# A change to a kernel

A Trainium2 kernel in raw Bass. Each change is traced through the code before it is run; then its result is given, and at the end why.

## The inputs

From the reference program:

~~~python
kernel_name = 'mk_gnn_preln_d4_gnn_r8_e872c0'
~~~

The reference program's inputs, by name, type and shape:

~~~text
x: float32 [12500, 64]
src: int32 [400000]
dst: int32 [400000]
edge_attr_32: float32 [400000, 32]
L0_gnn_W1: float32 [128, 64]
L0_gnn_b1: float32 [64]
L0_gnn_W2: float32 [64, 64]
L0_gnn_b2: float32 [64]
L1_gnn_W1_l: float32 [64, 128]
L1_gnn_b1: float32 [128]
L1_gnn_W1_r: float32 [64, 128]
L1_gnn_W2_l: float32 [128, 64]
L1_gnn_b2: float32 [64]
L1_gnn_W2_r: float32 [128, 64]
L2_gnn_W1: float32 [96, 128]
L2_gnn_b1: float32 [128]
L2_gnn_W2: float32 [128, 64]
L2_gnn_b2: float32 [64]
L2_gnn_W3: float32 [128, 128]
L2_gnn_b3: float32 [128]
L2_gnn_W4: float32 [128, 64]
L2_gnn_b4: float32 [64]
~~~

## The kernel

This version passes the check below. Parts that the changes do not touch are left out, as marked.

~~~python
import numpy as np
import concourse.bass as bass
from concourse import mybir
from contextlib import ExitStack
F32 = mybir.dt.float32
BF16 = mybir.dt.bfloat16
I32 = mybir.dt.int32
I16 = mybir.dt.int16
U8 = mybir.dt.uint8
F16 = mybir.dt.float16
ALU = mybir.AluOpType
ACT = mybir.ActivationFunctionType
AX = mybir.AxisListType.X
PART = 128
NODES, D = 12500, 64
EDGES, DE = 400000, 32
HID = 128
TILES = EDGES // PART
# ... lines 19 to 21 left out
SLOT = 4
SLOTS = 4
UNROLL = SLOT * SLOTS
ITERS = -(-(TILES + BLOCKS - 1) // UNROLL)
STEPS = ITERS * UNROLL
# ... lines 27 to 29 left out
MAP_CHUNKS = MAPPED // PART
STEP_COLS = MAPPED + UNROLL
# ... lines 32 to 48 left out
GROUPS = (ITERS * SLOTS + SLOTS) * SLOT_G
# ... lines 50 to 66 left out
ADJ_BLOCKS = ITERS * SLOTS * SLOT_G * GROUP // PART
# ... lines 68 to 71 left out
def gnn_kernel(nc, A, out):
    ctx = ExitStack()
    with ctx:
# ... lines 75 to 80 left out
        def S(name):
            if name not in sems:
                sems[name] = ctx.enter_context(nc.semaphore(name))
            return sems[name]
# ... lines 85 to 88 left out
        scan_table = dram("scan_table", (ITERS * SLOTS // 2, PART, 2 * SLOT * D))
# ... lines 90 to 92 left out
        r_table = dram("r_table", (NODES_PAD, HID))
# ... lines 94 to 105 left out
        tile_row = sb("tile_row", [1, STEP_COLS], I16)
# ... lines 107 to 118 left out
        rows = sb("rows", [PART, SLOTS, SLOT, HID])
# ... lines 120 to 123 left out
        w1_cat = sb("w1_cat", [2 * D, HID])
        w2_cat = sb("w2_cat", [HID, 2 * D])
        b1_col = sb("b1_col", [HID, 1])
        b2_row = sb("b2_row", [PART, D])
        w_r = sb("w_r", [D + 1, HID])
        w_e = sb("w_e", [SLOT * DE, HID])
        w_agg = sb("w_agg", [HID, D])
        b_agg = sb("b_agg", [D + 1, D])
        w3_h = sb("w3_h", [D + 1, HID])
        w_fold = sb("w_fold", [HID, HID])
        w3_a = sb("w3_a", [D, HID])
        b3_col = sb("b3_col", [HID, 1])
        w4 = sb("w4", [HID, D])
# ... lines 137 to 144 left out
        rows0 = rows[:, :, :, :].rearrange("p s k f -> p (s k f)").rearrange("p (n k f) -> p n k f", n=DEPTH, f=D)
        ps = ctx.enter_context(nc.psum_tensor("ps", [PART, 8, 512], F32))
# ... lines 147 to 150 left out
        def code_bufs(a):
# ... lines 152 to 154 left out
            return dict(hot=codes[:, 0:GROUP_CHUNKS * PART], low=codes[:, GROUP_CHUNKS * PART:2 * GROUP_CHUNKS * PART],
# ... lines 156 to 161 left out
        def adj_bufs(a):
            return dict(oh_hot=a("oh_hot", [PART, 2, SLOT_G, HOT], BF16), oh_low=a("oh_low", [PART, 2, SLOT_G, PART], BF16))
        def prep_bufs(a):
# ... lines 165 to 167 left out
            halves = big[:, 0:MAP_CHUNKS * PART].bitcast(I16).rearrange("p (k c e) -> p k c e", k=2, e=PART)
            return dict(ends=big[:, 0:2 * TILES].bitcast(I32).rearrange("p (k t) -> p k t", k=2), st_idx=a("st_idx", [PART, 2, MAP_CHUNKS], I16),
# ... lines 170 to 178 left out
                        foldT=a("foldT", [D, PART + D + 1]), rel16=halves[:, 0, :, :], mask16=halves[:, 1, :, :].bitcast(BF16),
# ... lines 180 to 182 left out
        def l0_bufs(a):
            part = PARTS_G * (PART + BLOCKS)
            return dict(hc=a("hc0", [PART, 2, CH, D]), qst=a("qst", [PART, 2, CH, D]), pres=a("pres", [PART, CH, D]),
                        hT=big[0:D + 1, part:part + 2 * CH_N].rearrange("p (b f) -> p b f", b=2))
        def ring_bufs(a):
            return dict(adj=a("ring", [PART, 4, HALF_B, PART], BF16))
        def l0_loop_bufs(a):
            pairs = lambda n, bufs: big[:, n * PAIRS_E:(n + bufs) * PAIRS_E].rearrange("p (b e) -> p b e", b=bufs)
            rel = a("rel_row", [PART, 2, 2, SLOT_E], I16)
            over = rel[:, :, :, :].rearrange("p b n e -> p (b n e)")[:, 0:2 * CH * D].bitcast(F32)
            return dict(rel=rel, mask=a("mask_row", [PART, DEPTH, PAIRS_E], BF16), over=over.rearrange("p (g f) -> p g f", f=D),
                        ohT=a("ohT", [PART, 2, SLOT_E], BF16), carry=a("carry", [PART, D]),
                        joined=pairs(0, 2), pre=pairs(2, 2), scan=pairs(4, 2), scanT=pairs(6, SLOTS))
        def sum_bufs(a):
            return dict(oh=a("oh_sum", [PART, SLOTS, SLOT, PART]))
        def l1_bufs(a):
            return dict(cat=a("cat1", [PART, CH, 2 * D]), catT=a("catT", [PART, CH_N]), h1T=a("h1T", [PART, CH_N]),
                        zst=a("zst", [PART, CH, D]), spare=a("zspare", [PART, CH, D]))
        rows_w = rows[:, :, :, :].rearrange("p s k f -> p (s k f)")
        PAIR = dict(cat=rows_w[:, 0:2 * PART].rearrange("p (b f) -> p b f", b=2), catT=rows_w[:, 2 * PART:4 * PART],
                    h1T=rows_w[:, 4 * PART:6 * PART], sums=rows_w[:, 6 * PART:6 * PART + 2 * (D + 1)].rearrange("p (b f) -> p b f", b=2),
                    inv=rows_w[:, 7 * PART + 16:7 * PART + 18],
                    spare=rows_w[:, 8 * PART:8 * PART + CH * D].rearrange("p (g f) -> p g f", f=D), z=squares)
        TURN = dict(hc=rows_w[:, 0:PART].rearrange("p (b f) -> p b f", b=2), hT=rows_w[0:D + 1, PART:3 * PART],
                    rst=rows_w[:, 3 * PART:5 * PART].rearrange("p (b f) -> p b f", b=2),
                    sums=rows_w[:, 5 * PART:6 * PART].rearrange("p (b f) -> p b f", b=2),
                    cen=rows_w[:, 6 * PART:7 * PART].rearrange("p (b f) -> p b f", b=2),
                    squares=rows_w[:, 12 * PART:13 * PART].rearrange("p (b f) -> p b f", b=2),
                    norm=rows_w[:, 13 * PART:13 * PART + 8].rearrange("p (k b) -> p k b", b=2))
# ... lines 212 to 219 stand in the diff
                        spare=a("pieces_spare", [PART, CH, D]), norm=a("norm", [PART, 2, 4, CH]))
        with ExitStack() as l0_stack:
            kept = lambda name, shape, dt=F32: sb(name, shape, dt, l0_stack)
            GRP = code_bufs(kept)
            MP, L0 = stage(lambda a: (prep_bufs(a), l0_bufs(a)))
            ADJ = adj_bufs(kept)
            L0E = stage(l0_loop_bufs)
        SUM, L1, L2R, RING = (stage(m) for m in (sum_bufs, l1_bufs, l2_pre_bufs, ring_bufs))
        L2E, L2P = stage(lambda a: (l2_loop_bufs(a), l2_post_bufs(a)))
        L3 = dict(sums=rows[:, 0, 0, :].rearrange("p (b f) -> p b f", b=2))
        def bad_groups(eng):
            eng.wait_ge(S("bad_known"), 1)
            _, (bad,) = nc.values_load_multi_w_load_instructions(bad_row[0:1, 0:1], engines=[eng.engine], min_val=0,
                                                                 max_val=GROUPS)
            return bad
        block = ctx.enter_context(nc.Block())
        NORMS = ("l0", "l1a", "l2", "l3")
        DENSE = {"l1a": 0, "l1b": 1, "l3": 2}
        def finish(sp):
            sp.wait_ge(S("result"), 1)
            sp.dma_start(out[0:(BLOCKS - 1) * PART, :].rearrange(blocked, p=PART), x_sb[:, 0:BLOCKS - 1, :]
# ... lines 241 to 244 left out
        def _(sp):
            sp.dma_start(MP["ends"][:, :, :], A["tile_ends"].unsqueeze(0).to_broadcast([PART, 2, TILES])).then_inc(S("ends_spread"), 16)
            sp.dma_start(MP["first"][:, :], A["grains"]).then_inc(S("grains_loaded"), 16)
            sp.dma_start(x_sb[:, 0:BLOCKS - 1, :],
                         A["x"][0:(BLOCKS - 1) * PART, :].rearrange(blocked, p=PART)).then_inc(S("x_loaded"), 16)
            sp.wait_ge(S("x_zeroed"), 1)
            sp.dma_start(x_sb[0:LAST_ROWS, BLOCKS - 1, :], A["x"][(BLOCKS - 1) * PART:, :]).then_inc(S("x_loaded"), 16)
            for name, dst_ap in (("L1_gnn_W1_l", w1_cat[0:D, :]),
                                 ("L1_gnn_W1_r", w1_cat[D:2 * D, :]), ("L1_gnn_W2_l", w2_cat[:, 0:D]),
                                 ("L1_gnn_W2_r", w2_cat[:, D:2 * D]), ("L2_gnn_W2", w_agg[:, :]), ("L2_gnn_W4", w4[:, :])):
                sp.dma_start(dst_ap, A[name]).then_inc(S("weights"), 16)
            row = lambda name: A[name].rearrange("(o f) -> o f", o=1)
            column = lambda name: A[name].rearrange("(f o) -> f o", o=1)
            W1 = A["L0_gnn_W1"]
# ... lines 259 to 263 left out
            sp.dma_start(w_r[0:D, :], A["L2_gnn_W1"][0:D, :]).then_inc(S("weights"), 16)
            sp.dma_start(w_r[D:D + 1, :], row("L2_gnn_b1")).then_inc(S("weights"), 16)
            for k in range(SLOT):
                sp.dma_start(w_e[k * DE:(k + 1) * DE, :], A["L2_gnn_W1"][D:D + DE, :]).then_inc(S("weights"), 16)
            sp.dma_start(w3_h[0:D, :], A["L2_gnn_W3"][0:D, :]).then_inc(S("weights"), 16)
            sp.dma_start(w3_a[:, :], A["L2_gnn_W3"][D:2 * D, :]).then_inc(S("weights"), 16)
# ... lines 270 to 274 left out
            for h in range(2):
                sp.dma_start(w_msg[h * D:(h + 1) * D, h * D:(h + 1) * D], A["L0_gnn_W2"]).then_inc(S("weights"), 16)
            sp.wait_ge(S("steps_mapped"), 1)
            sp.dma_start(step_rows[0:1, :], tile_row[:, 0:MAPPED]).then_inc(S("steps_stored"), 16)
# ... lines 279 to 282 left out
            with sp.Fori(0, CHUNKS // 2) as i:
# ... lines 284 to 296 left out
            def node_rows(n, b):
                if not isinstance(n, int) or n >= SLOTS:
# ... lines 299 to 302 left out
            def mask_rows(g, q):
                if not isinstance(g, int) or g >= 2:
                    sp.wait_ge(S("l0_scan"), g * SLOTS - SLOTS)
                streams = step_mask[bass.ds(g * UNROLL, UNROLL), :].rearrange("(n h j) e -> h n j e", n=SLOTS, h=2)
# ... lines 307 to 327 left out
            def slot_ahead(b, s, stores=True):
                n = b * DEPTH + (AHEAD + s)
                place = AHEAD + s
                if s % 2 == 0 and (not isinstance(n, int) or n < ITERS * SLOTS + 2):
                    node_rows(n, place // 2 % 2)
                g = b * 2 + (1 + s // SLOTS)
                if s % SLOTS == 0 and (not isinstance(g, int) or g < ITERS):
# ... lines 335 to 338 left out
                if s % 2 and (not isinstance(m, int) or 0 <= m < ITERS * SLOTS):
# ... lines 340 to 342 left out
            with sp.Fori(1, ADJ_BLOCKS - 1) as b:
                for s in range(DEPTH):
                    slot_ahead(b, s)
            for s in range(ITERS * SLOTS + SCAN_LAG - (ADJ_BLOCKS - 1) * DEPTH - AHEAD):
                slot_ahead(ADJ_BLOCKS - 1, s)
            for b in range(2):
                sp.wait_ge(S(f"scan_stored{b}"), 16 * ITERS)
# ... lines 350 to 355 left out
            sp.dma_start(x_sb[:, 0:BLOCKS - 1, :],
                         A["x"][0:(BLOCKS - 1) * PART, :].rearrange(blocked, p=PART)).then_inc(S("x_loaded"), 16)
            sp.wait_ge(S("x_zeroed"), 2)
            sp.dma_start(x_sb[0:LAST_ROWS, BLOCKS - 1, :], A["x"][(BLOCKS - 1) * PART:, :]).then_inc(S("x_loaded"), 16)
            def adjacency_blocks(layer):
# ... lines 361 to 365 left out
                                 adjacency[k % 2][bass.ds(b + k // 2, 1), :, :].rearrange("o p f -> (o p) f")
                                 ).then_inc(S(f"adj_half{k}"), 16)
                for k in range(4):
                    half(0, k, layer != "l1b")
                with sp.Fori(1, HALF_B) as i:
                    for k in range(4):
                        half(i * 2, k, False)
            bad = bad_groups(sp)
            sp.wait_ge(S("sum_nodes"), 1)
            with sp.If(bad == 0):
                adjacency_blocks("l1a")
                adjacency_blocks("l1b")
            with sp.Else():
                sp.dma_start(h1_table.rearrange(blocked, p=PART), h_sb[:, :, :]).then_inc(S("sum_table"), 16)
                with sp.Fori(0, CHUNKS) as c:
                    sp.wait_ge(S("z_staged"), c + 1)
                    sp.dma_start(z_table[bass.ds(c * CH_N, CH_N), :].rearrange(blocked, p=PART), L1["zst"][:, :, :]
                                 ).then_inc(S("z_stored"), 16)
                sp.wait_ge(S("z_stored"), 16 * CHUNKS)
                with sp.Fori(0, CHUNKS) as c:
                    sp.wait_ge(S("r_staged"), c + 1)
                    sp.dma_start(r_table[bass.ds(c * CH_N, CH_N), :].rearrange(blocked, p=PART), L2R["rst"][:, :, :]
# ... lines 388 to 393 stand in the diff
            with sp.Else():
                sp.dma_start(h3_table.rearrange(blocked, p=PART), h_sb[:, :, :]).then_inc(S("sum_table"), 16)
                finish(sp)
        @block.gpsimd
        def _(pool):
            nc.gpsimd.memset(x_sb[:, BLOCKS - 1, :], 0.0).then_inc(S("x_zeroed"), 1)
            nc.gpsimd.iota(iota_f[:, :], [[1, PART]], base=0, channel_multiplier=0,
                           allow_small_or_imprecise_dtypes=True).then_inc(S("iotas"), 1)
            nc.gpsimd.iota(iota_p[:, :], [[0, 1]], base=0, channel_multiplier=1,
                           allow_small_or_imprecise_dtypes=True).then_inc(S("iotas"), 1)
            nc.gpsimd.iota(iota_hot[:, :], [[CODE, BLOCKS], [1, GROUP]], base=0, channel_multiplier=0,
                           allow_small_or_imprecise_dtypes=True).then_inc(S("iotas"), 1)
            pool.wait_ge(S("map_idx"), 1)
            for c in range(MAP_CHUNKS):
                nc.gpsimd.indirect_dma_start(out=GRP["got"][:, c, :], out_offset=None, in_=A["tile_table"],
                                             in_offset=bass.IndirectOffsetOnAxis(MP["cur"][:, c:c + 1], 0)).then_inc(S("map_got"), 16)
            def gathers0():
                with pool.Fori(0, ADJ_BLOCKS) as b:
                    for s in range(DEPTH):
                        pool.wait_ge(S("l0_idx"), b * DEPTH + (s + 1))
                        pool.sem_inc(S("pool_begun"), 1)
                        if s == 0:
                            nc.gpsimd.indirect_dma_start(out=GRP["near_got"][:, :], out_offset=None, in_=A["dst"].rearrange("(t e) -> t e", e=GRAINS),
# ... lines 417 to 422 left out
            def gathers(layer, table, width, turn=0):
                ready = turn * (ITERS + 1) * SLOTS
                with pool.Fori(0, ITERS) as i:
                    for s in range(SLOTS):
                        pool.wait_ge(S(f"{layer}_idx"), i * SLOTS + (ready + s + 1))
                        pool.sem_inc(S("pool_begun"), 1)
                        for k in range(SLOT):
                            nc.gpsimd.indirect_dma_start(
                                out=rows[:, s, k, 0:width], out_offset=None, in_=table,
# ... lines 432 to 434 left out
            for t in range(GROUP_BATCHES):
                if t >= BATCH:
                    pool.wait_ge(S("group_rows"), t - BATCH + 1)
                for c in range(t * BATCH, min((t + 1) * BATCH, REAL_CHUNKS)):
                    nc.gpsimd.indirect_dma_start(out=MP["win"][:, c, :, :].rearrange("p k e -> p (k e)"), out_offset=None, in_=A["windows"],
# ... lines 440 to 444 left out
            for b in range(2):
                pool.wait_ge(S(f"scan_stored{b}"), 16 * ITERS)
# ... lines 447 to 462 left out
            pool.wait_ge(S("r_ready"), 2)
            gathers("l2", r_table, HID)
# ... lines 465 to 468 left out
        def _(act):
            def indices(layer, i, s):
                nc.scalar.copy(idx[:, s, :], src_st[:, bass.ds(i * UNROLL + s * SLOT, SLOT)]).then_inc(S(f"{layer}_idx"), 1)
# ... lines 472 to 477 left out
            def q_chunk(c, b):
# ... lines 479 to 481 left out
                if not isinstance(c, int):
# ... lines 483 to 487 left out
            with act.Fori(1, CHUNKS // 2) as i:
# ... lines 489 to 491 left out
            for part in (slice(0, MAP_FIRST), slice(MAP_FIRST, MAP_CHUNKS)):
                sources = GRP["got"][:, part, 0:PART]
                nc.scalar.copy(sources.bitcast(F32), sources).then_inc(S("map_src"), 1)
            for t in range(MAP_BATCHES):
                act.wait_ge(S("map_turned"), t + 1)
                width = min(BATCH, MAP_CHUNKS - t * BATCH) * PART
                cols = slice(t * BATCH * PART, t * BATCH * PART + width)
                nc.scalar.copy(src_st[:, cols], ps[:, 2 * (t % 2), 0:width])
                nc.scalar.copy(rel_st[:, cols], ps[:, 2 * (t % 2) + 1, 0:width]).then_inc(S("map_done"), 1)
            for t in range(GROUP_BATCHES):
                act.wait_ge(S("group_turned"), t + 1)
                width = min(BATCH, REAL_CHUNKS - t * BATCH) * PART
                cols = slice(t * BATCH * PART, t * BATCH * PART + width)
# ... lines 505 to 512 left out
            def relu0(m, s):
                act.wait_ge(S("l0_preT"), m + 1)
                if not isinstance(m, int) or m >= 2:
                    act.wait_ge(S("l0_msg"), m - 1)
                nc.scalar.activation(L0E["pre"][:, s % 2, :], ps[:, 1, 0:PAIRS_E], ACT.Relu).then_inc(S("l0_relu"), 1)
            def turned0(m, s, done):
                act.wait_ge(S("l0_turn"), m + 1)
                if not isinstance(m, int) or m >= SLOTS:
                    act.wait_ge(S(f"scan_stored{s // 2 % 2}"), done * 16)
                nc.scalar.copy(L0E["scanT"][:, s % SLOTS, :], ps[:, 1, PAIRS_E:]).then_inc(S("l0_turned"), 1)
            def slot0(b, s):
# ... lines 524 to 529 left out
                if not isinstance(n, int) or n >= 2:
                    turned0(n - 2, (s - 2) % SLOTS, b * 2 + (s - 2) // SLOTS)
            def indices0(b, s):
                if s == 0:
                    if not isinstance(b, int) or b:
# ... lines 535 to 543 left out
            with act.Fori(2, ADJ_BLOCKS) as b:
# ... lines 545 to 547 left out
            for m in range(ITERS * SLOTS - 2, ITERS * SLOTS):
                turned0(m, m % SLOTS, m // SLOTS)
            def sums(layer):
                used = DENSE[layer] * ITERS * SLOTS
                for s in range(SLOTS):
                    indices("sum", 0, s)
                with act.Fori(0, ITERS) as i:
# ... lines 555 to 557 left out
            def source_pair(m):
# ... lines 559 to 564 left out
                if not isinstance(m, int):
                    act.wait_ge(S("r_stored"), m * 16)
                nc.scalar.copy(TURN["rst"], ps[:, 3, 0:2 * HID].rearrange("p (b f) -> p b f", b=2)).then_inc(S("r_staged"), 1)
# ... lines 568 to 572 left out
            with act.If(bad == 0):
                with act.Fori(0, HALF_B) as m:
# ... lines 575 to 579 left out
                with act.Fori(1, HALF_B) as m:
                    source_pair(m)
                act.wait_ge(S("r_stored"), 16 * HALF_B)
                act.sem_inc(S("r_ready"), 1)
            with act.Else():
                sums("l1a")
                with act.Fori(0, CHUNKS) as c:
                    act.wait_ge(S("l1_cat"), c + 1)
                    nc.scalar.copy(L1["catT"][:, :], ps[:, 0:2, :].rearrange("p b f -> p (b f)")[:, 0:CH_N]).then_inc(S("l1_catT"), 1)
                    act.wait_ge(S("l1_hid"), c + 1)
                    for b in range(2):
                        ins = nc.scalar.activation(L1["h1T"][:, b * CH_N // 2:(b + 1) * CH_N // 2], ps[:, 2 + b, 0:CH_N // 2],
                                                   ACT.Relu, bias=b1_col[:, :])
                    ins.then_inc(S("l1_h1T"), 1)
                    act.wait_ge(S("l1_zy"), c + 1)
                    nc.scalar.copy(L1["zst"][:, :, :], ps[:, 4:6, :].rearrange("p b (g f) -> p (b g) f", f=2 * D)[:, 0:CH, 0:D]
                                   ).then_inc(S("z_staged"), 1)
                    act.wait_ge(S("z_stored"), c * 16 + 16)
                sums("l1b")
                standard_deviation("l2")
                with act.Fori(0, CHUNKS) as c:
                    act.wait_ge(S("l2_hT"), c + 1)
                    nc.scalar.copy(L2R["hT"][0:D, :], ps[0:D, 0:2, :].rearrange("p b f -> p (b f)")[:, 0:CH_N]).then_inc(S("l2_hT_out"), 1)
                    act.wait_ge(S("l2_r"), c + 1)
                    nc.scalar.copy(L2R["rst"][:, :, :], ps[:, 2:4, :].rearrange("p b (g f) -> p (b g) f", f=HID)[:, 0:CH, :]
                                   ).then_inc(S("r_staged"), 1)
                    act.wait_ge(S("r_stored"), c * 16 + 16)
            def attributes(i, s):
                _, tiles = nc.values_load_multi_w_load_instructions(
# ... lines 609 to 633 stand in the diff
                act.wait_ge(S("l3_variance"), n + 1)
                nc.scalar.activation(L2P["norm"][:, n % 2, 2, :], L2P["norm"][:, n % 2, 1, :], ACT.Sqrt, bias=eps_t[:, :],
                                     scale=1.0 / D).then_inc(S("l3_deviation"), 1)
            for n in range(CHUNKS):
                act.wait_ge(S("l2_mT"), n + 1)
                nc.scalar.copy(L2P["mT"][:, :], ps[:, 0:2, :].rearrange("p b f -> p (b f)")[:, 0:CH_N])
                nc.scalar.copy(L2P["hT"][:, :], ps[0:D + 1, 2:4, :].rearrange("p b f -> p (b f)")[:, 0:CH_N]).then_inc(S("l2_mT_out"), 1)
                act.wait_ge(S("l2_g"), n + 1)
                nc.scalar.activation(L2P["gT"][:, :].rearrange("p (b f) -> p b f", b=2), ps[:, 4:6, 0:CH_N // 2], ACT.Relu,
                                     bias=b3_col[:, :]).then_inc(S("l2_gT"), 1)
                if n >= 2:
                    deviation3(n - 2)
            for n in range(CHUNKS - 2, CHUNKS):
                deviation3(n)
            with act.If(bad == 0):
                with act.Fori(0, HALF_B - 1) as i:
                    act.wait_ge(S("l3_x"), i + 1)
                    nc.scalar.dma_start(out[bass.ds(i * (2 * PART), 2 * PART), :].rearrange(blocked, p=PART),
                                        x_sb[:, bass.ds(i * 2, 2), :]).then_inc(S("out_stored"), 16)
                act.wait_ge(S("l3_x"), HALF_B)
                nc.scalar.dma_start(out[(BLOCKS - 2) * PART:(BLOCKS - 1) * PART, :], x_sb[:, BLOCKS - 2, :]).then_inc(S("out_stored"), 16)
                nc.scalar.dma_start(out[(BLOCKS - 1) * PART:, :], x_sb[0:LAST_ROWS, BLOCKS - 1, :]).then_inc(S("out_stored"), 16)
# ... lines 656 to 659 left out
        def _(dve):
# ... lines 661 to 699 left out
            link(vec.tensor_scalar(junk[:, 0:TILES], MP["ends"][:, 0, :], MP["cols"][:, 1:2], 0.0, ALU.is_lt, ALU.add,
                                   accum_out=MP["cols"][:, 2:3]))
            link(vec.tensor_scalar(junk[:, TILES:2 * TILES], MP["ends"][:, 1, :], MP["cols"][:, 0:1], 0.0, ALU.is_lt, ALU.add,
# ... lines 703 to 715 left out
            for m in range(MAP_MMS):
                cols = slice(m * MAP_COLS, (m + 1) * MAP_COLS)
                dve.wait_ge(S("steps_summed"), m + 1)
                link(vec.tensor_tensor(junk[0:1, 0:MAP_COLS], ps[0:1, 2 * (m % 2), 0:MAP_COLS], iota_v[0:1, cols], ALU.add))
                vec.tensor_scalar(tile_row[:, cols], junk[0:1, 0:MAP_COLS], float(TILES - 1), None, ALU.min)
# ... lines 721 to 751 left out
            def blocks_of(i, s):
                _, got = nc.values_load_multi_w_load_instructions(
                    block_row[:, bass.ds(i * UNROLL + s * SLOT, SLOT)], engines=[dve.engine], min_val=0, max_val=BLOCKS,
                    skip_runtime_bounds_check_because="block_row is clamped to BLOCKS when it is made")
                return got
            def one_hot(out_ap, source, i, s):
                for k in range(SLOT):
                    ins = vec.tensor_scalar(out_ap[:, k, :], iota_f[:, :], source[:, bass.ds(i * UNROLL + s * SLOT + k, 1)],
                                            None, ALU.is_equal)
                return ins
            def add_up(layer, width, i, s, bank, m):
                got = blocks_of(i, s)
                for k in range(SLOT):
                    target = acc(width)[:, bass.ds(got[k], 1), :].rearrange("p o f -> p (o f)")
                    vec.tensor_tensor(target, target, bank[:, k * width:(k + 1) * width], ALU.add).then_inc(S(f"{layer}_added"), 1)
                    dve.wait_ge(S(f"{layer}_added"), m * SLOT + k + 1)
# ... lines 768 to 776 left out
            def q_ahead(c, b):
                if not isinstance(c, int) or c >= 2:
# ... lines 779 to 801 left out
            with dve.Fori(1, CHUNKS // 2) as i:
# ... lines 803 to 809 left out
            link(vec.tensor_tensor_scan(MP["before"][:, 1:], MP["ones"][:, 0:BLOCKS], ps[:, 6, 0:BLOCKS], 0.0, ALU.mult, ALU.add))
# ... lines 811 to 818 left out
            for part in (slice(0, MAP_FIRST), slice(MAP_FIRST, MAP_CHUNKS)):
# ... lines 820 to 828 left out
            for t in range(GROUP_BATCHES):
                count = min(BATCH, REAL_CHUNKS - t * BATCH)
                chunks = slice(t * BATCH, t * BATCH + count)
# ... lines 832 to 846 left out
                if t == 2:
                    dve.wait_ge(S("folded"), 2)
                    vec.tensor_copy(w_fold[:, :], ps[:, 0, 0:HID])
                    link(vec.tensor_tensor(w3_h[:, :], w3_h[:, :], ps[0:D + 1, 0, HID:2 * HID], ALU.add))
# ... lines 851 to 859 left out
            def ohT0(n, s, i):
                dve.wait_ge(S(f"l0_rel{s // 2}"), i * 16 + 16)
                if not isinstance(n, int) or n >= 2:
                    dve.wait_ge(S("l0_pre"), n - 1)
                vec.tensor_scalar(L0E["ohT"][:, s % 2, :], L0E["rel"][:, s // 2, s % 2, :], iota_p[:, :], None, ALU.is_equal).then_inc(S("l0_ohT"), 1)
            def join0(n, s, b):
                dve.wait_ge(S(f"l0_rows{s}"), b * (16 * SLOT) + 16 * SLOT)
                dve.wait_ge(S("l0_pre"), n + 1)
                if not isinstance(n, int) or n >= 2:
                    dve.wait_ge(S("l0_preT"), n - 1)
                vec.tensor_tensor(L0E["joined"][:, s % 2, :].rearrange("p (j h f) -> p h j f", j=SLOT // 2, h=2),
                                  ps[:, 0, 0:SLOT * D].rearrange("p (h j f) -> p h j f", h=2, f=D),
                                  rows0[:, s, :, :].rearrange("p (h j) f -> p h j f", h=2), ALU.add).then_inc(S("l0_joined"), 1)
            def scan0(m, s, b):
                dve.wait_ge(S("l0_msg"), m + 1)
                dve.wait_ge(S(f"l0_mask{s // SLOTS}"), b * 32 + 32)
                if not isinstance(m, int) or m >= 2:
                    dve.wait_ge(S("l0_turn"), m - 1)
                if not isinstance(m, int) or m >= 1:
# ... lines 879 to 886 left out
            def low0(b, s):
                n1 = b * DEPTH + s + 1
                if not isinstance(n1, int) or n1 >= 2:
# ... lines 890 to 893 left out
            def slot0(b, s):
# ... lines 895 to 898 left out
                if not isinstance(m, int) or m >= 0:
# ... lines 900 to 909 left out
            with dve.Fori(1, ADJ_BLOCKS - 1) as b:
# ... lines 911 to 947 left out
            with dve.Fori(ADJ_BLOCKS - 1, ADJ_BLOCKS) as b:
                for s in range(DEPTH):
                    slot0(b, s)
            scan0(ITERS * SLOTS - 1, DEPTH - 1, ADJ_BLOCKS - 1)
# ... lines 952 to 973 left out
            with dve.Fori(0, CHUNKS // 2) as i:
                for b in range(2):
                    add_maxima(i * 2 + b, b, i)
            def sums(layer, width):
                done = DENSE[layer] * ITERS * SLOTS
                clear("sum", width, DENSE[layer])
                for s in range(SLOTS):
                    one_hot(SUM["oh"][:, s, :, :], rel_st, 0, s).then_inc(S("sum_oh"), 1)
                with dve.Fori(0, ITERS) as i:
                    for s in range(SLOTS):
                        dve.wait_ge(S("sum_sum"), i * SLOTS + (done + s + 1))
                        add_up("sum", width, i, s, ps[:, s, :], i * SLOTS + (done + s))
                        one_hot(SUM["oh"][:, s, :, :], rel_st, i + 1, s).then_inc(S("sum_oh"), 1)
# ... lines 987 to 996 left out
            def block_sums(layer, width):
                with dve.Fori(0, HALF_B) as i:
# ... lines 999 to 1010 left out
            pieces_of(D + 1, slice(0, BLOCKS), h_sb[:, :, :], squares, 0)
            link(vec.memset(rows[:, :, :, D:D + 1], 1.0))
            dve.sem_inc(S("sum_nodes"), 1)
            def node_pair(i):
                pair = bass.ds(i * 2, 2)
                if not isinstance(i, int):
# ... lines 1017 to 1069 left out
            with dve.If(bad == 0):
                node_pair(0)
                with dve.Fori(1, HALF_B) as i:
# ... lines 1073 to 1076 left out
                with dve.Fori(0, CHUNKS) as c:
# ... lines 1078 to 1081 left out
                with dve.Fori(1, HALF_B) as i:
                    update_pair(i)
                dve.sem_inc(S("r_ready"), 1)
            with dve.Else():
# ... lines 1086 to 1092 left out
                with dve.Fori(0, CHUNKS) as c:
# ... lines 1094 to 1111 left out
                        lambda: vec.tensor_reduce(small[:, 0, :], x_sb[:, :, :], AX, ALU.add),
                        lambda: vec.tensor_scalar(small[:, 0, :], small[:, 0, :], 1.0 / D, None, ALU.mult),
                        lambda: vec.tensor_tensor(h_sb[:, :, :], x_sb[:, :, :], mean, ALU.subtract),
                        lambda: vec.tensor_tensor(squares, h_sb[:, :, :], h_sb[:, :, :], ALU.mult))):
                    step().then_inc(S("l2_pair"), 1)
                    dve.wait_ge(S("l2_pair"), k + 1)
                vec.tensor_reduce(small[:, 1, :], squares, AX, ALU.add).then_inc(S("variance"), 1)
                dve.wait_ge(S("deviation"), NORMS.index("l2") + 1)
                dve.sem_inc(S("dve_begun"), 1)
                vec.reciprocal(small[:, 3, :], small[:, 2, :]).then_inc(S("l2_pair"), 1)
                dve.wait_ge(S("l2_pair"), 8)
                normed(h_sb[:, :, :], 0, BLOCKS).then_inc(S("l2_pair"), 1)
                vec.memset(L2R["hT"][D:D + 1, :], 1.0)
                dve.wait_ge(S("l2_pair"), 9)
                with dve.Fori(0, CHUNKS) as c:
                    vec.tensor_copy(L2R["hc"][:, :, :], h_sb[:, bass.ds(c * CH, CH), :]).then_inc(S("l2_h"), 1)
                    dve.wait_ge(S("l2_hT"), c + 1)
                dve.sem_inc(S("r_ready"), 1)
            clear("l2", HID)
            dve.wait_ge(S("r_ready"), 2)
            for s in range(SLOTS):
                one_hot(L2E["oh"][:, s, :, :], rel_st, 0, s).then_inc(S("l2_oh"), 1)
# ... lines 1134 to 1156 stand in the diff
                if n >= 2:
                    dve.wait_ge(S("l2_mT"), n - 1)
                vec.tensor_tensor(L2P["m"][:, n % 2, :, :], acc(HID)[:, g, :], broadcast(deg_inv[:, g], [PART, CH, HID]), ALU.mult)
                vec.tensor_copy(L2P["hi"][:, n % 2, :, 0:D], h_sb[:, g, :])
                vec.tensor_copy(L2P["hi"][:, n % 2, :, D:D + 1], has_edge[:, g].unsqueeze(2)).then_inc(S("l2_nodes"), 1)
            def update2(n):
                g = order[n]
                x, h, norm = x_sb[:, g, :], h_sb[:, g, :], [L2P["norm"][:, n % 2, k, :] for k in range(4)]
                dve.wait_ge(S("l2_out"), n + 1)
                y = ps[:, 6 + n % 2, 0:CH * D].rearrange("p (g f) -> p g f", f=D)
                link(vec.tensor_tensor(x, x, y, ALU.add))
                dve.sem_inc(S("l2_x"), 1)
                link(vec.tensor_tensor(x, x, b4_row[:, :].unsqueeze(1).to_broadcast([PART, CH, D]), ALU.add))
                link(vec.tensor_reduce(norm[0], x, AX, ALU.add))
                link(vec.tensor_scalar(norm[0], norm[0], 1.0 / D, None, ALU.mult))
                link(vec.tensor_tensor(h, x, broadcast(norm[0], [PART, CH, D]), ALU.subtract))
                link(vec.tensor_tensor(L2P["squares"][:, :, :], h, h, ALU.mult))
                link(vec.tensor_reduce(norm[1], L2P["squares"][:, :, :], AX, ALU.add))
                dve.sem_inc(S("l3_variance"), 1)
            def sources3(n):
                g = order[n]
# ... lines 1178 to 1195 left out
            with dve.If(bad == 0):
                with dve.Fori(0, HALF_B) as i:
# ... lines 1198 to 1211 left out
        def _(pe):
            mm = nc.tensor.matmul
# ... lines 1214 to 1216 left out
            mm(ps[:, 0, 0:1], MP["tri"][:, 0, :], MP["cols"][:, 4:5], start=True, stop=True).then_inc(S("block_summed"), 1)
            pe.wait_ge(S("block_cols"), 2)
            mm(ps[:, 0, 1:2], MP["tri"][:, 1, :], MP["cols"][:, 6:7], start=True, stop=True).then_inc(S("block_summed"), 1)
            pe.wait_ge(S("block_cols"), 3)
            mm(ps[:, 4, 0:BLOCKS], MP["ones"][:, :], MP["diag"][:, 0:BLOCKS], start=True, stop=True).then_inc(S("block_summed"), 1)
            for m in range(MAP_MMS):
                cols = slice(m * MAP_COLS, (m + 1) * MAP_COLS)
                if m >= 2:
                    pe.wait_ge(S("steps_read"), m - 1)
                mm(ps[0:1, 2 * (m % 2), 0:MAP_COLS], MP["cols"][:, 7:8], begun[:, cols], start=True, stop=True)
                mm(ps[0:1, 2 * (m % 2) + 1, 0:MAP_COLS], ones_col, begun[:, cols], start=True, stop=True).then_inc(S("steps_summed"), 1)
            pe.wait_ge(S("steps_read"), MAP_MMS)
            turned = lambda rows_, b0, k: ps[0:rows_, b0 + k // 4, (k % 4) * PART:(k % 4 + 1) * PART]
            def q_chunk(c, b, first=False, last=False):
# ... lines 1231 to 1238 left out
                for n in range(PARTS_G):
                    ins = mm(ps[:, 6, 0:BLOCKS], MP["low_hot"][0:CLERKS, b, n, :], MP["high_hot"][0:CLERKS, b, n, :],
# ... lines 1241 to 1243 left out
                if not isinstance(c, int) or c >= 2:
                    pe.wait_ge(S("l0_piece"), c * 4 - 4)
                    pe.wait_ge(S("q_staged"), c - 1)
                for k in range(CH):
                    ins = mm(turned(PART, 2 + 2 * b, k), L0["hT"][:, b, k * PART:(k + 1) * PART], w_pq[:, :], start=True, stop=True)
# ... lines 1249 to 1251 left out
            with pe.Fori(1, CHUNKS // 2 - 1) as i:
# ... lines 1253 to 1257 left out
            mm(ps[:, 7, 0:BLOCKS], MP["upto"][:, :], MP["hist"][:, :], start=True, stop=False)
            mm(ps[:, 7, 0:BLOCKS], MP["ones"][:, :], MP["before"][:, 0:BLOCKS], start=False, stop=True).then_inc(S("nodes_counted"), 1)
            pe.wait_ge(S("grains_counted"), 2)
            for k, begin in enumerate((1, 2, 0)):
                ins = mm(ps[:, 7, PART:PART + REAL_CHUNKS], MP["odd"][:, k, :],
# ... lines 1263 to 1273 left out
            for t in range(GROUP_BATCHES):
# ... lines 1275 to 1287 left out
                if t == 1:
                    pe.wait_ge(S("fold_turned"), 1)
                    mm(ps[:, 0, 0:HID], MP["foldT"][:, 0:PART], w3_a[:, :], start=True, stop=True)
                    mm(ps[0:D + 1, 0, HID:2 * HID], MP["foldT"][:, PART:], w3_a[:, :], start=True, stop=True).then_inc(S("folded"), 1)
            pe.wait_ge(S("group_done"), GROUP_BATCHES)
            def blocks0(i, s):
                _, got = nc.values_load_multi_w_load_instructions(
                    block_row[:, bass.ds(i * UNROLL + s * SLOT, SLOT)], engines=[pe.engine], min_val=0, max_val=BLOCKS,
                    skip_runtime_bounds_check_because="block_row is clamped to BLOCKS when it is made")
                return got
            def expand0(n, s, got):
                pe.wait_ge(S("l0_ohT"), n + 1)
                if not isinstance(n, int) or n >= 1:
                    pe.wait_ge(S("l0_joined"), n)
                for k in range(SLOT):
                    for piece in range(3):
                        ins = mm(ps[:, 0, k * D:(k + 1) * D], L0E["ohT"][:, s % 2, k * PART:(k + 1) * PART],
# ... lines 1305 to 1307 left out
            def pairs0(m, s, i):
                pe.wait_ge(S("l0_joined"), m + 1)
                if not isinstance(m, int) or m >= 1:
                    pe.wait_ge(S("l0_relu"), m)
                if not isinstance(m, int) or m >= 3:
                    pe.wait_ge(S("l0_turned"), m - 2)
                pe.sem_inc(S("pe_begun"), 1)
                for j in range(SLOT // 2):
                    ins = nc.tensor.transpose(ps[:, 1, j * PART:(j + 1) * PART],
                                              L0E["joined"][:, s % 2, j * PART:(j + 1) * PART], ident[:, :])
                ins.then_inc(S("l0_preT"), 1)
            def msg0(m, s, i):
                pe.wait_ge(S("l0_relu"), m + 1)
                if not isinstance(m, int) or m >= 1:
                    pe.wait_ge(S("l0_scan"), m)
                mm(ps[:, 2, 0:PAIRS_E], w_msg[:, :], L0E["pre"][:, s % 2, :], start=True, stop=True).then_inc(S("l0_msg"), 1)
            def turn0(m, s, related):
                pe.wait_ge(S("l0_scan"), m + 1)
                pe.wait_ge(S("l0_relu"), related)
                if not isinstance(m, int) or m >= 1:
# ... lines 1328 to 1333 left out
            def build0(i, s, pair):
                n = i * SLOTS + s
                pe.wait_ge(S("l0_hot"), n + 1)
                if not isinstance(n, int) or n >= 1:
                    pe.wait_ge(S("l0_evac"), n * 2 - 1 + pair)
                for g in range(pair * HALF_G, (pair + 1) * HALF_G):
                    at = (g % 2) * GROUP_COLS
                    ins = mm(ps[:, 4 + g // 2, at:at + HOT], ADJ["oh_low"][:, s % 2, g, :], ADJ["oh_hot"][:, s % 2, g, :],
                             start=True, stop=True)
                ins.then_inc(S("l0_built"), 1)
            def slot0(i, s):
                n = i * SLOTS + s
                if not isinstance(n, int) or n >= 1:
# ... lines 1347 to 1352 left out
                if not isinstance(n, int) or n >= 2:
# ... lines 1354 to 1357 left out
            with pe.Fori(1, ITERS) as i:
                for s in range(SLOTS):
                    slot0(i, s)
            last = ITERS * SLOTS - 1
            msg0(last, last % SLOTS, ITERS)
            for m in (last - 1, last):
                turn0(m, m % 2, last + 1)
            mm(ps[0:1, 0, 511:512], GRP["sum"][:, :], ones_col, start=True, stop=True).then_inc(S("bad_total"), 1)
            def sums(layer, width):
                turn = DENSE[layer]
                with pe.Fori(0, ITERS) as i:
                    for s in range(SLOTS):
                        pe.wait_ge(S(f"sum_rows{s}"), i * (16 * SLOT) + 16 * SLOT * (turn * ITERS + 1))
                        pe.wait_ge(S("sum_oh"), i * SLOTS + (turn * (ITERS + 1) * SLOTS + s + 1))
                        for k in range(SLOT):
                            ins = mm(ps[:, s, k * width:(k + 1) * width], SUM["oh"][:, s, k, :], rows[:, s, k, 0:width],
                                     start=True, stop=True)
                        ins.then_inc(S("sum_sum"), 1)
            def hidden_turn(m):
                pe.wait_ge(S("l1_nodes"), m + 1)
                if not isinstance(m, int) or m:
# ... lines 1379 to 1382 left out
            def hidden(m):
                pe.wait_ge(S("l1_catT"), m + 1)
                mm(ps[:, 3, 0:2 * PART], w1_cat[:, :], PAIR["catT"], start=True, stop=True).then_inc(S("l1_hid"), 1)
            def hidden_out(m):
                pe.wait_ge(S("l1_h1T"), m + 1)
                if not isinstance(m, int) or m:
                    pe.wait_ge(S("l1_y"), m)
                for k in range(2):
                    ins = mm(turned(PART, 4, k), PAIR["h1T"][:, k * PART:(k + 1) * PART], w2_cat[:, :], start=True, stop=True)
# ... lines 1392 to 1398 left out
            def source_out(m):
                pe.wait_ge(S("l2_hT_out"), m + 1)
                for k in range(2):
                    ins = mm(turned(PART, 3, k), TURN["hT"][:, k * PART:(k + 1) * PART], w_r[:, :], start=True, stop=True)
                ins.then_inc(S("l2_r"), 1)
            def block_sums(layer, width, between=()):
                t = split(width, BLOCKS)
                def half(i, k, first):
# ... lines 1407 to 1409 left out
                    for h in range(HALF_B):
# ... lines 1411 to 1413 left out
                        ins = mm(ps[:, k // 2, 0:3 * width], RING["adj"][:, k, h, :],
# ... lines 1415 to 1419 left out
                with pe.Fori(1, HALF_B) as i:
# ... lines 1421 to 1424 left out
                for work in between:
                    work(HALF_B - 1)
# ... lines 1427 to 1432 left out
            with pe.Else():
                sums("l1a", D + 1)
                pe.wait_ge(S("sum_added"), STEPS)
                with pe.Fori(0, CHUNKS) as c:
# ... lines 1437 to 1441 left out
                    for b in range(2):
                        ins = mm(ps[:, 2 + b, 0:CH_N // 2], w1_cat[:, :], L1["catT"][:, b * CH_N // 2:(b + 1) * CH_N // 2],
                                 start=True, stop=True)
                    ins.then_inc(S("l1_hid"), 1)
                    pe.wait_ge(S("l1_h1T"), c + 1)
                    for k in range(CH):
                        ins = mm(turned(PART, 4, k), L1["h1T"][:, k * PART:(k + 1) * PART], w2_cat[:, :], start=True, stop=True)
                    ins.then_inc(S("l1_zy"), 1)
                pe.wait_ge(S("z_staged"), CHUNKS)
                pe.wait_ge(S("sum_nodes"), 2)
                sums("l1b", D)
                pe.wait_ge(S("sum_added"), 2 * STEPS)
                with pe.Fori(0, CHUNKS) as c:
                    pe.wait_ge(S("l2_h"), c + 1)
                    pe.sem_inc(S("pe_begun"), 1)
                    for k in range(CH):
                        ins = nc.tensor.transpose(turned(D, 0, k), L2R["hc"][:, k, :], ident[:, :])
                    ins.then_inc(S("l2_hT"), 1)
                    pe.wait_ge(S("l2_hT_out"), c + 1)
                    for k in range(CH):
                        ins = mm(turned(PART, 2, k), L2R["hT"][:, k * PART:(k + 1) * PART], w_r[:, :], start=True, stop=True)
                    ins.then_inc(S("l2_r"), 1)
# ... lines 1464 to 1497 stand in the diff
                pe.wait_ge(S("l2_nodes"), n + 1)
                if n >= 1:
                    pe.wait_ge(S("l2_mT_out"), n)
                for k in range(CH):
                    nc.tensor.transpose(turned(PART, 0, k), L2P["m"][:, n % 2, k, :], ident[:, :])
                for k in range(CH):
                    ins = nc.tensor.transpose(turned(D + 1, 2, k), L2P["hi"][:, n % 2, k, :], ident[:, :])
                ins.then_inc(S("l2_mT"), 1)
            def update2(n):
                pe.wait_ge(S("l2_gT"), n + 1)
                if n >= 2:
                    pe.wait_ge(S("l2_x"), n - 1)
                for k in range(CH):
                    ins = mm(ps[:, 6 + n % 2, k * D:(k + 1) * D], L2P["gT"][:, k * PART:(k + 1) * PART], w4[:, :], start=True, stop=True)
                ins.then_inc(S("l2_out"), 1)
            def hidden2(n):
                pe.wait_ge(S("l2_mT_out"), n + 1)
                if n >= 1:
                    pe.wait_ge(S("l2_gT"), n)
                for b in range(2):
                    mm(ps[:, 4 + b, 0:CH_N // 2], w_fold[:, :], L2P["mT"][:, halves[b]], start=True, stop=False)
                    ins = mm(ps[:, 4 + b, 0:CH_N // 2], w3_h[:, :], L2P["hT"][:, halves[b]], start=False, stop=True)
# ... lines 1520 to 1534 left out
def kernel(**inputs):
# ... lines 1536 to 1539 left out
    arrays["edge_attr_T"] = np.ascontiguousarray(
        np.asarray(inputs["edge_attr_32"]).reshape(TILES, PART, DE).transpose(0, 2, 1))
    src, dst = (np.asarray(inputs[name]) for name in ("src", "dst"))
    tiles = np.concatenate([np.full(1, -1, dst.dtype), dst])
    arrays["tile_ends"] = np.ascontiguousarray(dst.reshape(TILES, PART)[:, [0, PART - 1]].T)
    arrays["tile_table"] = np.concatenate([src.reshape(TILES, PART), tiles[:-1].reshape(TILES, PART)[:, 0:1], dst.reshape(TILES, PART)], axis=1)
# ... lines 1546 to 1557 left out
~~~

## The check

Each version is built for the chip and then run in the instruction-level simulator with its race detector on. The run must end, and the outputs must be finite and agree with the reference within bounds. A version can fail by a data race, a semaphore race, a deadlock, NaN or inf, wrong values, a read of memory that it has not written, or a refusal by the build. The simulator fills memory that was never written with NaN and refuses most reads of bytes that still belong to an earlier tile.

## Change 1, to the kernel above

~~~diff
--- before.py
+++ after.py
@@ -212,8 +212,8 @@
         def l2_pre_bufs(a):
             return dict(hc=a("hc2", [PART, CH, D]), hT=a("hT2", [D + 1, CH_N]), rst=a("rst", [PART, CH, HID]))
         def l2_loop_bufs(a):
-            return dict(oh=a("oh2", [PART, SLOTS, SLOT, PART]), ea=a("ea", [SLOT * DE, SLOTS, PART]),
-                        act=a("act2", [PART, 2, SLOT, HID]))
+            return dict(oh=a("oh2", [PART, SLOTS, SLOT, PART]), ea=a("ea", [2 * DE, SLOTS, 2, PART]),
+                        act=a("act2", [PART, SLOTS, SLOT, HID]))
         def l2_post_bufs(a):
             return dict(m=a("m2", [PART, 2, CH, HID]), hi=a("hi", [PART, 2, CH, D + 1]), mT=a("mT", [PART, CH_N]),
                         hT=a("hTi", [D + 1, CH_N]), gT=a("gT", [PART, CH_N]), squares=a("squares", [PART, CH, D]),
@@ -388,6 +388,21 @@
                                  ).then_inc(S("r_stored"), 16)
                 sp.wait_ge(S("r_stored"), 16 * CHUNKS)
                 sp.sem_inc(S("r_ready"), 1)
+            def attributes(i, s):
+                _, tiles = nc.values_load_multi_w_load_instructions(
+                    tile_row[:, bass.ds(i * UNROLL + s * SLOT, SLOT)], engines=[sp.engine], min_val=0, max_val=TILES - 1,
+                    skip_runtime_bounds_check_because="tile_row is clamped to TILES - 1 when it is made")
+                if not isinstance(i, int):
+                    sp.wait_ge(S("l2_pre"), i * SLOTS + (s + 1 - SLOTS))
+                for k in range(SLOT):
+                    sp.dma_start(L2E["ea"][k // 2 * DE:(k // 2 + 1) * DE, s, k % 2, :], A["edge_attr_T"][bass.ds(tiles[k], 1), :, :]
+                                 .rearrange("o f e -> (o f) e")).then_inc(S(f"l2_ea{s}"), 16)
+            sp.wait_ge(S("r_ready"), 2)
+            for s in (0, 2):
+                attributes(0, s)
+            with sp.Fori(1, ITERS) as i:
+                for s in (0, 2):
+                    attributes(i, s)
             sp.wait_ge(S("sum_nodes"), 3)
             with sp.If(bad == 0):
                 adjacency_blocks("l3")
@@ -609,25 +624,27 @@
                     tile_row[:, bass.ds(i * UNROLL + s * SLOT, SLOT)], engines=[act.engine], min_val=0, max_val=TILES - 1,
                     skip_runtime_bounds_check_because="tile_row is clamped to TILES - 1 when it is made")
                 for k in range(SLOT):
-                    nc.scalar.dma_start(L2E["ea"][k * DE:(k + 1) * DE, s, :], A["edge_attr_T"][bass.ds(tiles[k], 1), :, :]
+                    nc.scalar.dma_start(L2E["ea"][k // 2 * DE:(k // 2 + 1) * DE, s, k % 2, :], A["edge_attr_T"][bass.ds(tiles[k], 1), :, :]
                                         .rearrange("o f e -> (o f) e")).then_inc(S(f"l2_ea{s}"), 16)
             def relu2(n, s, i):
                 act.wait_ge(S("l2_joined"), n + 1)
-                joined = L2E["act"][:, s % 2, :, :].rearrange("p k f -> p (k f)")
+                joined = L2E["act"][:, s, :, :].rearrange("p k f -> p (k f)")
                 nc.scalar.activation(joined, joined, ACT.Relu).then_inc(S("l2_relu"), 1)
                 indices("l2", i + 1, s)
             for s in range(SLOTS):
                 indices("l2", 0, s)
             act.wait_ge(S("r_ready"), 2)
-            for s in range(SLOTS):
+            for s in (1, 3):
                 attributes(0, s)
             for s in range(SLOTS):
                 relu2(s, s, 0)
-                attributes(1, s)
+                if s % 2:
+                    attributes(1, s)
             with act.Fori(1, ITERS - 1) as i:
                 for s in range(SLOTS):
                     relu2(i * SLOTS + s, s, i)
-                    attributes(i + 1, s)
+                    if s % 2:
+                        attributes(i + 1, s)
             for s in range(SLOTS):
                 relu2((ITERS - 1) * SLOTS + s, s, ITERS - 1)
             def deviation3(n):
@@ -1134,23 +1151,22 @@
             def join2(n, s, i):
                 dve.wait_ge(S(f"l2_rows{s}"), i * (16 * SLOT) + 16 * SLOT)
                 dve.wait_ge(S("l2_pre"), n + 1)
-                if not isinstance(n, int) or n >= 2:
-                    dve.wait_ge(S("l2_sum"), n - 1)
-                vec.tensor_tensor(L2E["act"][:, s % 2, :, :], ps[:, 0:SLOT, 0:HID], rows[:, s, :, :], ALU.add
+                halves = lambda t: t.rearrange("p (b k) f -> p b (k f)", b=2)
+                vec.tensor_tensor(halves(L2E["act"][:, s, :, :]), ps[:, s % 2 * 2:s % 2 * 2 + 2, 0:2 * HID], halves(rows[:, s, :, :]), ALU.add
                                   ).then_inc(S("l2_joined"), 1)
             def gather2(m, s, i):
                 dve.wait_ge(S("l2_sum"), m + 1)
-                add_up("l2", HID, i, s, ps[:, 4 + s % 2, :], m)
+                add_up("l2", HID, i, s, ps[:, 4 + s, :], m)
                 one_hot(L2E["oh"][:, s, :, :], rel_st, i + 1, s).then_inc(S("l2_oh"), 1)
-            join2(0, 0, 0)
-            for s in range(1, SLOTS):
+            for s in range(SLOTS):
                 join2(s, s, 0)
-                gather2(s - 1, s - 1, 0)
+            gather2(0, 0, 0)
             with dve.Fori(1, ITERS) as i:
                 for s in range(SLOTS):
                     join2(i * SLOTS + s, s, i)
-                    gather2(i * SLOTS + (s - 1), (s - 1) % SLOTS, i + (s - 1) // SLOTS)
-            gather2(ITERS * SLOTS - 1, SLOTS - 1, ITERS - 1)
+                    gather2(i * SLOTS + (s - 3), (s - 3) % SLOTS, i + (s - 3) // SLOTS)
+            for s in range(1, SLOTS):
+                gather2((ITERS - 1) * SLOTS + s, s, ITERS - 1)
             order = [slice(c * CH, (c + 1) * CH) for c in reversed(range(CHUNKS))]
             def means2(n):
                 g = order[n]
@@ -1464,34 +1480,31 @@
                 pe.wait_ge(S("r_staged"), CHUNKS)
             def pre2(n, s, i):
                 pe.wait_ge(S(f"l2_ea{s}"), i * (16 * SLOT) + 16 * SLOT)
-                if not isinstance(n, int) or n >= 1:
-                    pe.wait_ge(S("l2_joined"), n)
-                for k in range(SLOT):
-                    strip = slice(k * DE, (k + 1) * DE)
-                    ins = mm(ps[:, k, 0:HID], L2E["ea"][strip, s, :], w_e[strip, :], start=True, stop=True)
+                if not isinstance(n, int) or n >= 2:
+                    pe.wait_ge(S("l2_joined"), n - 1)
+                for k in (0, 2, 1, 3):
+                    strip = slice(k // 2 * DE, (k // 2 + 1) * DE)
+                    ins = mm(ps[:, s % 2 * 2 + k // 2, k % 2 * HID:(k % 2 + 1) * HID], L2E["ea"][strip, s, k % 2, :], w_e[strip, :], start=True, stop=True)
                 ins.then_inc(S("l2_pre"), 1)
             def sum2(m, s, i):
                 pe.wait_ge(S("l2_relu"), m + 1)
                 pe.wait_ge(S("l2_oh"), m + 1)
-                if not isinstance(m, int) or m >= 2:
-                    pe.wait_ge(S("l2_added"), (m - 1) * SLOT)
+                if not isinstance(m, int) or m >= SLOTS:
+                    pe.wait_ge(S("l2_added"), (m - (SLOTS - 1)) * SLOT)
                 for k in range(SLOT):
-                    ins = mm(ps[:, 4 + s % 2, k * HID:(k + 1) * HID], L2E["oh"][:, s, k, :], L2E["act"][:, s % 2, k, :],
+                    ins = mm(ps[:, 4 + s, k * HID:(k + 1) * HID], L2E["oh"][:, s, k, :], L2E["act"][:, s, k, :],
                              start=True, stop=True)
                 ins.then_inc(S("l2_sum"), 1)
-            def slot2(i, s):
-                for lag, work in ((0, pre2), (1, sum2)):
-                    sl, it = (s - lag) % SLOTS, i + (-1 if s < lag else 0)
-                    m = i * SLOTS + (s - lag)
-                    if isinstance(m, int) and not 0 <= m < ITERS * SLOTS:
-                        continue
-                    work(m, sl, it)
-            for s in range(SLOTS):
-                slot2(0, s)
-            with pe.Fori(1, ITERS) as i:
+            for n in range(2 * SLOTS):
+                pre2(n, n % SLOTS, n // SLOTS)
+                if n >= 2:
+                    sum2(n - 2, (n - 2) % SLOTS, (n - 2) // SLOTS)
+            with pe.Fori(2, ITERS) as i:
                 for s in range(SLOTS):
-                    slot2(i, s)
-            slot2(ITERS, 0)
+                    pre2(i * SLOTS + s, s, i)
+                    sum2(i * SLOTS + (s - 2), (s - 2) % SLOTS, i + (s - 2) // SLOTS)
+            for s in (2, 3):
+                sum2((ITERS - 1) * SLOTS + s, s, ITERS - 1)
             pe.wait_ge(S("l2_added"), STEPS)
             halves = [slice(b * CH_N // 2, (b + 1) * CH_N // 2) for b in range(2)]
             def turn2(n):
~~~

### Trace

1. Hunks in order.
- `l2_loop_bufs`: `ea` becomes [64, 4, 2, 128], and `act2` goes from two buffers to four.
- SP block: a new `attributes` loop for slots 0 and 2. It uses `l2_ea0`, `l2_ea2`, a wait on `l2_pre`, and a wait on `r_ready`.
- ACT: `attributes` runs only for slots 1 and 3, and relu indexes `act` by `s`.
- DVE: `join2` reads two banks of 256 columns and loses its `l2_sum` wait. `gather2` reads bank 4+s and now lags by 3.
- PE: `pre2` uses a bank pair chosen by s%2 and waits for `l2_joined` n-1. `sum2` uses bank 4+s, waits for `l2_added` of m-3 slots, and lags by 2, with a new prologue and epilogue.

2. Space. Is the 6 KiB growth safe? `oh2` is 4·4·128·4 = 8192 bytes, `ea` 4096 and `act2` 8192, so 20480. BLOCKS is 98. With CH·128 inside two banks, CH is likely 7, so the post buffers are m 7168, hi 3640, three of 3584, squares and spare 1792 each, norm 224: 25368. The stage comes to 45848. The `ring` stage is 4·49·128·2 = 50176 bytes and is larger. The body of `stage` is left out, but if stages share their base, as the separate calls suggest, the peak does not move.

3. Layout of the attributes. Tile k goes to partitions 32·(k//2), index k%2, shape [32,128], from a source row of the same shape. `pre2` reads `L2E["ea"][strip, s, k % 2, :]` with `w_e[strip, :]` on the same partitions 0-31 or 32-63. Every 32-row strip of `w_e` is loaded with the same rows D:D+DE, so using strips 0 and 1 for all four tiles gives the same product.

4. PSUM shape. For s=0, k=0 and 1 write bank 0 columns 0:128 and 128:256, and k=2 and 3 write bank 1. For s=1 they use banks 2 and 3. `halves` maps k to (k//2, (k%2)·128), which matches for `act` and `rows`. Two row tiles could collide if they shared a bank; the Trainium skill's PSUM page warns of that for different row tiles. Here row 0 always goes to the even bank and row 32 to the odd one, so none is shared. `start=True` on k=1 clears bits in k=0's bank, but nothing accumulates there. `join2` has one PSUM and one SBUF input, both legal for VectorE.

5. PE order: pre0, pre1, pre2, sum0, pre3, sum1, ..., pre7, sum5. The loop at i=2 gives pre8, sum6. At s=0, sum m=4i-2 has slot (0-2)%4=2 and iteration i-1, correct. The last trip, i=201 (ITERS=202), ends with pre807, sum805. The epilogue does 806 and 807. Every index occurs once.

6. DVE order: join0..3, gather0, then join4, gather1, join5, gather2, join6, gather3, join7, gather4. At s=0 the gather slot is (-3)%4=1 with iteration i-1; at s=3 it is slot 0, iteration i. The final trip ends with join807, gather804, and the tail does 805, 806, 807 with slots 1, 2, 3. Complete.

7. Is `act[s]` overwritten while sum n-4 reads it, now that join's wait is gone? join4 comes after gather0, whose `dve.wait_ge(S("l2_sum"), m + 1)` demands sum0 complete. join5 follows gather1. In general join n follows gather n-4, so the moved order supplies the wait. sum n-4 also waited for relu n-4, so ACT's in-place write is ordered too.

8. Are pre banks reused early? pre n waits `l2_joined` ≥ n-1, so join n-2, the last reader of the same bank pair, is done. join n-1 may be running, on the other pair. pre8 waits for 7, meaning joins 0..6. Safe.

9. Sum banks: sum4 waits `l2_added` ≥ (4-3)·4 = 4, gather0's four adds. sum m therefore follows gather m-4 on bank 4+s. Each add carries its own increment, so the wait is for completion. `oh[s]` is rewritten after `l2_sum` m+1, and sum m waits `l2_oh` ≥ m+1: four initial ones plus one per gather, so sum4 needs gather0.

10. Banks 6 and 7 are newly used here. sum2 waits `l2_oh`, which DVE raises only after `r_ready` 2, and earlier readers fed that. Afterwards update2 writes bank 6 only past `pe.wait_ge(S("l2_added"), STEPS)`, when all gathers are finished.

11. `ea` reuse and semaphore. SP at i, s waits `l2_pre` ≥ 4i+s-3: for i=1, s=0, value 1, meaning pre 0 is complete. pre 0 itself had waited `l2_ea0` ≥ 64, so all four earlier DMAs had landed and counts of two trips cannot mix. ACT refills slot 1 after relu 1, which implies join1 and pre1. Each `l2_ea{s}` has one issuer. SP covers i=0..201; ACT covers 0, 1 and then i+1 up to 201. PE's target i·64+64 matches.

12. First DMA into `ea` by SP: does old data still live there? SP waits `r_ready` ≥ 2, the same gate as ACT. In the good branch ACT and DVE raise it; in the other SP raises one and DVE the other, so SP does not wait on itself alone. SP's issue is later than its own ring DMAs, and PE consumed these before the updates that precede DVE's increment. Some interior lines of those branches are left out.

13. `tile_row` read on SP: written by DVE, and SP already passed `sp.wait_ge(S("steps_mapped"), 1)`. The largest index is 201·16+8+3=3227, inside the mapped columns. SP holds 4 values per call, fewer than ACT did before.

14. Deadlock? pre n needs join n-2, whose preceding gather n-6 needs sum n-6, which PE issued before sum n-3 and pre n. sum n-2 needs relu n-2, hence join n-2 and nothing newer; its `l2_added` target is gather n-6, which precedes join n-2. `ea` for pre7 needs relu3, hence join3, which precedes gather0. Rows for join n need the index copy after relu n-4. SP needs only pre n-4. No cycle. SP reaches `sum_nodes` 3 after its loop, and that increment does not need SP's later work.

15. l3's ring overlays the larger stage. SP starts it after `sum_nodes` 3, and both old (39704) and new sizes lie inside the ring's 50176 bytes, so no new overlap arises.

16. Weighing: no fault is found. The riskiest new access is `join2` writing `act[s]` without its own wait; the gather's `l2_sum` wait four slots back closes it. What remains is the hidden stage allocator and SP register use. The forecast is a pass.

Verdict before the run: it passes the check (chance of passing: 88 in 100).

### Result

The version passed the check. It also gave the right result on a Trainium2 chip.

## Why change 1 passed

A near version failed with a data race:

~~~text
PsumBankConflict: PSUM bank conflict (core 0): DVE READ(ps) and the earlier PE WRITE(ps) both use PSUM bank 0, partitions 0-31, and nothing orders them: the earlier instruction is PE instruction #40451 and engine DVE is only synchronized with PE instructions through #40450.
Prior Instruction I-9842 :  PE Matmult wait:S[l2_ea1]>=64 out=[dt.float32@ps_set+128:[[4096, 128], [1, 128]]] in=[dt.float32@w_e_set:[[128, 32], [1, 128]], dt.float32@ea_set+128:[[512, 32], [1, 128]]] start_tensor_calc=True stop_tensor_calc=True tile_size=(32, 128) tile_position=(0, 0) 
[cut]
~~~

From that version to this one (the hunks that bear on the fault; 3 others are left out):

~~~diff
--- before.py
+++ after.py
@@ -1152,5 +1152,6 @@
                 dve.wait_ge(S(f"l2_rows{s}"), i * (16 * SLOT) + 16 * SLOT)
                 dve.wait_ge(S("l2_pre"), n + 1)
-                vec.tensor_tensor(L2E["act"][:, s, :, :], ps[:, 0:SLOT, s % 2 * HID:(s % 2 + 1) * HID], rows[:, s, :, :], ALU.add
+                halves = lambda t: t.rearrange("p (b k) f -> p b (k f)", b=2)
+                vec.tensor_tensor(halves(L2E["act"][:, s, :, :]), ps[:, s % 2 * 2:s % 2 * 2 + 2, 0:2 * HID], halves(rows[:, s, :, :]), ALU.add
                                   ).then_inc(S("l2_joined"), 1)
             def gather2(m, s, i):
@@ -1482,7 +1483,7 @@
                 if not isinstance(n, int) or n >= 2:
                     pe.wait_ge(S("l2_joined"), n - 1)
-                for k in range(SLOT):
-                    strip = slice(k * DE, (k + 1) * DE)
-                    ins = mm(ps[:, k, s % 2 * HID:(s % 2 + 1) * HID], L2E["ea"][strip, s, :], w_e[strip, :], start=True, stop=True)
+                for k in (0, 2, 1, 3):
+                    strip = slice(k // 2 * DE, (k // 2 + 1) * DE)
+                    ins = mm(ps[:, s % 2 * 2 + k // 2, k % 2 * HID:(k % 2 + 1) * HID], L2E["ea"][strip, s, k % 2, :], w_e[strip, :], start=True, stop=True)
                 ins.then_inc(S("l2_pre"), 1)
             def sum2(m, s, i):
~~~

The easiest place to break was the overlap between `pre2(n+1)` and `join2(n)`. `pre2` now waits only for `l2_joined` at n-1, so join n may still be reading PSUM when pre n+1 writes. `ps[:, s % 2 * 2 + k // 2, ...]` keeps this right: even slots use banks 0 and 1, odd slots banks 2 and 3. Pre n+2, the next user of the pair, waits for join n.

The near version split by columns instead. Its `ps[:, k, s % 2 * HID:(s % 2 + 1) * HID]` let slots 0 and 1 share banks 0 to 3. The message shows PE instruction #40451, waiting on `S[l2_ea1]>=64` and writing `ps_set+128`: slot 1, k=0, bank 0, columns 128 to 255. DVE was ordered with PE only through #40450. The DVE instruction is not named; it is likely `join2` for slot 0, reading columns 0 to 127. Disjoint columns did not help.

The deciding rule, from the message and the Trainium skill's PSUM page, is that two engines must be ordered per bank and quadrant, not per address. The same page's row-tile rule also holds: partitions 0-31 of `ea` feed only banks 0 and 2, partitions 32-63 only banks 1 and 3.

The trace in hindsight. The forecast was right. Step 8 decided it: pre n waits for join n-2, while join n-1 reads "the other pair". Step 4 closed the row-tile risk. One side remark in step 13 is false as written: SP loads 4 values per call, the same as ACT did before; only the count per trip is lower, 8 against ACT's earlier 16. The verdict does not rest on it. Recounted: 20480 and 25368 bytes give 45848; pre8 waits for 7; sum4 waits for 4 adds; the last index is 3227. Step 2 guessed CH and the body of `stage`; steps 12 and 15 leaned on left-out branch lines. The pass settles those doubts for this build and simulator run, and the chip run gave the right result.

To carry over. When a wait is relaxed so that TensorE fills PSUM for one slot while VectorE reads another, check that the two slots use different banks, not just different columns of one bank. When matmuls from several row tiles are repacked into fewer banks, check also that concurrent row tiles do not share a bank.
